# A change to a kernel

A Trainium2 kernel in raw Bass. Each change is traced through the code before it is run; then its result is given, and at the end why.

## The inputs

From the reference program:

~~~python
kernel_name = 'mk_adj_ffn_d1_adj_r2_5cd2df'
~~~

The reference program's inputs, by name, type and shape:

~~~text
x: float32 [8, 1024, 128]
adj: int32 [1024, 1024]
L0_gnn_Wq: float32 [128, 128]
L0_gnn_bq: float32 [128]
L0_gnn_Wk: float32 [128, 128]
L0_gnn_bk: float32 [128]
L0_gnn_Wv: float32 [128, 128]
L0_gnn_bv: float32 [128]
L0_gnn_Wo: float32 [128, 128]
L0_gnn_bo: float32 [128]
L0_gnn_gamma: float32 [128]
L0_gnn_beta: float32 [128]
L0_ffn_Wg: float32 [128, 8]
L0_ffn_bg: float32 [8]
L0_ffn_W1: float32 [8, 128, 256]
L0_ffn_b1: float32 [8, 256]
L0_ffn_W2: float32 [8, 256, 128]
L0_ffn_b2: float32 [8, 128]
~~~

## The kernel

This version passes the check below. Parts that the changes do not touch are left out, as marked.

~~~python
import collections
from contextlib import ExitStack
import numpy as np
import concourse.bass as bass
from concourse import mybir
F32 = mybir.dt.float32
BF16 = mybir.dt.bfloat16
I32 = mybir.dt.int32
U32 = mybir.dt.uint32
ALU = mybir.AluOpType
ACT = mybir.ActivationFunctionType
AXIS = mybir.AxisListType
P = 128
BATCH, SEQ, D = 8, 1024, 128
HEADS, DH = 4, 32
EXPERTS, HIDDEN = 8, 256
BLOCK = 512
TILES = BLOCK // P
TOKENS = BATCH * SEQ
BLOCKS = TOKENS // BLOCK
CHUNKS = SEQ // P
STEPS = BLOCKS * CHUNKS
SQUARES = BLOCK // DH
LN_EPS = 1e-5
SCORE_SCALE = 1.0 / float(np.sqrt(DH))
CLIP = 10.0 * float(np.sqrt(DH))
LAG = 2
E_RING = 3
PARTS = 12
PAIRS = [(a, b) for a in range(EXPERTS) for b in range(a + 1, EXPERTS)]
NP = len(PAIRS)
ROOM = TOKENS // P + 1
SPARE = NP * ROOM
ROW = 260
ID_AT = 2 * D
NOWHERE = 1 << 20
FFN_TILES = (TOKENS + NP * (P - 1)) // P
WAY_IN = HIDDEN + 2
WIDE = WAY_IN + HIDDEN
XT_RING, XN_RING, W_RING, H_RING, O_RING = 9, 3, 3, 3, 6
def sure(v):
    return (v + 1) * TILES - NP * (P - 1) // P
GROUPS = [(12, 0, sure(12)), (14, sure(12), sure(14)), (15, sure(14), FFN_TILES)]
REST = len(GROUPS) - 1
GROUP_OF = {at: g for g, (_, at, _) in enumerate(GROUPS)}
MASKED_AT = GROUPS[REST][1]
LONGEST = max(end - at for _, at, end in GROUPS)
SLOTS = FFN_TILES + 2
SPREAD = [0, 1, 4, 9, 15, 22, 32, 34]
SPAN = SPREAD[-1] + 1
LOWEST = -3.0e38
def code_of(a, b):
    return float(SPREAD[a] + SPREAD[b])
def need(eng, sem, value):
    if value > 0:
        eng.wait_ge(sem, value)
LATE = BLOCKS - 2
def is_block(u):
    return 0 <= u < BLOCKS
def done(u):
    return min(max(u + 1, 0), BLOCKS)
def graph_transformer_layer(nc, x, adjT, wqT, bq, wkT, bk, wvT, bv, woT, bo, gamma, beta,
                            wg, bg, w1, b1T, w2, b2, out):
    ctx = ExitStack()
    with ctx:
        def sb(name, shape, dt=F32):
            return ctx.enter_context(nc.sbuf_tensor(name, shape, dt))
        def sem(name):
            return ctx.enter_context(nc.semaphore(name))
        def sems(name, n):
            return [sem(f"{name}_{k}") for k in range(n)]
        def bank(name, shape):
            return ctx.enter_context(nc.psum_tensor(name, shape, F32))
        x_blocks = x.rearrange("b n d -> (b n) d").rearrange("(v t p) d -> v p t d", t=TILES, p=P)
        out_rows = out.rearrange("b n d -> (b n) d")
        sorted_tiles = nc.dram_tensor("sorted_rows", (SPARE + 1, P, ROW), F32).ap()
# ... lines 77 to 85 left out
        pad_row = sb("pad_row", [P, ROW])
        bound_mem = sb("bound_mem", [P, 2, EXPERTS * WIDE])
        bound, bound_i = (m[:, :, 0:CHUNKS * BLOCK].rearrange("p h (c n) -> p h c n", n=BLOCK)
                          for m in (bound_mem[:], bound_mem[:].bitcast(I32)))
        w_proj = sb("w_proj", [P, 4, D])
        W_Q, W_K, W_V, W_O = range(4)
# ... lines 92 to 99 left out
        gamma_row, beta_row = (rows[:, k:k + 1, :].to_broadcast([P, TILES, D]) for k in range(2))
        wg_in = sb("wg_in", [P, EXPERTS])
        bg_in = sb("bg_in", [P, 1, EXPERTS])
        wg_sb = sb("wg_sb", [P, SPAN])
        bg_row = sb("bg_row", [P, 1, SPAN])
        b2_rep = sb("b2_rep", [P, EXPERTS, D])
        near = sb("near", [P, 6 * SEQ])
        near_u = near[:].bitcast(U32)
# ... lines 108 to 133 left out
        NG = len(GROUPS)
# ... lines 135 to 161 left out
        table = sb("table", [1, FFN_TILES, 4], I32)
# ... lines 163 to 181 left out
        def turned_x2_ps(v):
            return job_ps[1] if v < LATE - 2 else job_ps[0]
        def rank_ps(v):
            return job_ps[0] if v == 12 else job_ps[1]
        def turned_ps(v):
            return job_ps[1] if v == 1 else job_ps[0]
        def k_ps(v):
            return job_ps[1] if v <= 1 else job_ps[0]
        def v_ps(v):
            return job_ps[1] if v == 1 else job_ps[0]
        def q_ps(v):
            return (ctx_ps, job_ps[1], job_ps[0])[min(v, 2)]
        table_ps = [job_ps[0]] + [job_ps[1]] * (len(GROUPS) - 1)
        twice_ps = table_ps[REST][:, 2 * P:2 * P + GROUPS[REST][2] - GROUPS[REST][1]]
        experts, part_flat = bound_mem[:, 0, :], bound_mem[:, 1, :]
        B2_SPAN = (EXPERTS - 1) * WIDE + D
        b2_pair = sb("b2_pair", [P, B2_SPAN])
        xt_at = [6 * SEQ + (k - XT_RING) * ROW for k in range(XT_RING)]
# ... lines 200 to 202 left out
        o_at = [hid_at[-1] + 4 * P + k * D for k in range(O_RING)]
        wc_at = [k * 2 * WAY_IN for k in range(W_RING)]
        x2b_at = [W_RING * 2 * WAY_IN + k * D for k in range(2)]
        x_loaded = sems("x_loaded", 2)
        post_loaded = sems("post_loaded", 2)
# ... lines 208 to 223 left out
        score_ready = sem("score_ready")
        clipped = sem("clipped")
        exp_done = sem("exp_done")
        ctx_ready = sem("ctx_ready")
# ... lines 228 to 243 left out
        gamma_done = sem("gamma_done")
        x2_ready = sem("x2_ready")
        id_ready = sem("id_ready")
        best_ready = sem("best_ready")
        best_at_ready = sem("best_at_ready")
        code_ready = sem("code_ready")
        gates_spread = sem("gates_spread")
        one_hot_ready = sem("one_hot_ready")
        own_rank_ready = sem("own_rank_ready")
        slot_ready = sem("slot_ready")
        scattered = sems("scattered", 3)
        experts_loaded = sem("experts_loaded")
        b2_paired = sem("b2_paired")
        last_scaled = sem("last_scaled")
        n_row_ready = sem("n_row_ready")
        n_col_filled, n_col_ready = sem("n_col_filled"), sem("n_col_ready")
        over_ready, tiles_ready, t_col_ready = sem("over_ready"), sem("tiles_ready"), sem("t_col_ready")
        end_filled, end_ready, begin_ready = sem("end_filled"), sem("end_ready"), sem("begin_ready")
        inside_ready, owner_ready = sem("inside_ready"), sem("owner_ready")
        row_in_ready, row_of_ready = sem("row_in_ready"), sem("row_of_ready")
        ahead_ready, twice_ready, twice_own_ready = sem("ahead_ready"), sem("twice_ready"), sem("twice_own_ready")
        mask_ready, id_masked = sem("mask_ready"), sem("id_masked")
        left_ready, fit_ready, done_ready = sem("left_ready"), sem("fit_ready"), sem("done_ready")
        table_filled, table_ready = sem("table_filled"), sem("table_ready")
        xt_loaded = sems("xt_loaded", XT_RING)
        xt_filled = sem("xt_filled")
        xt_turned = sem("xt_turned")
        w_copied = sem("w_copied")
        hidden_pre = sem("hidden_pre")
        hidden_ready = sem("hidden_ready")
        y_ready = sem("y_ready")
        x2b_ready = sem("x2b_ready")
        o_ready = sem("o_ready")
        out_stored = sems("out_stored", XT_RING)
        both_minus, both_rstd = sem("both_minus_ready"), sem("both_rstd_ready")
        HALF0_D = CHUNKS // 2
        block = ctx.enter_context(nc.Block())
        @block.sync
        def _(sp):
            def row(ap, n, parts=P):
                return ap.rearrange("(a n) -> a n", a=1).to_broadcast([parts, n])
            def column(ap):
                return ap.rearrange("(p a) -> p a", a=1)
            def load_x(v):
                need(sp, ln["1"]["s_out"], v - 1)
                sp.dma_start(x_in[:, v % 2], x_blocks[v]).then_inc(x_loaded[v % 2], 16)
            load_x(0)
            for k, w in enumerate((wqT, wkT, wvT, woT)):
                sp.dma_start(w_proj[:, k, :], w).then_inc(proj_loaded, 16)
            for dst, src in ((bq_sb[:], column(bq)), (bk_sb[:], column(bk)), (bv_sb[:], column(bv)),
                             (bo_sb[:], column(bo))):
                sp.dma_start(dst, src).then_inc(proj_loaded, 16)
            load_x(1)
            by_chunk = adjT.rearrange("(c p) n -> p c n", p=P)
            for half in range(2):
# ... lines 299 to 304 left out
            sp.dma_start(wg_in[:], wg).then_inc(rows_loaded, 16)
            sp.dma_start(bg_in[:, 0, :], row(bg, EXPERTS)).then_inc(rows_loaded, 16)
            sp.dma_start(b2_rep[:], b2.rearrange("(a e) d -> a e d", a=1).to_broadcast([P, EXPERTS, D]))\
                .then_inc(rows_loaded, 16)
            sp.wait_ge(pads_ready, 1)
            sp.dma_start(sorted_tiles[SPARE], pad_row[:]).then_inc(spare_padded, 16)
            def load_post(v):
                need(sp, x2_ready, v - 1)
                sp.dma_start(x_post[:, v % 2], x_blocks[v]).then_inc(post_loaded[v % 2], 16)
            for u in range(BLOCKS):
# ... lines 315 to 318 left out
                if u == 1:
                    sp.dma_start(sorted_tiles[0:SPARE].rearrange("(n r) p d -> r p n d", r=ROOM)[0],
                                 pad_row[:].rearrange("p (a d) -> p a d", a=1).to_broadcast([P, NP, ROW]))\
                        .then_inc(spare_padded, 16)
            sp.wait_ge(clipped, STEPS - CHUNKS)
            wide = experts.rearrange("p (e w) -> p e w", e=EXPERTS)
            sp.dma_start(wide[:, :, 0:HIDDEN], w1.rearrange("e d h -> d e h")).then_inc(experts_loaded, 16)
            for k in range(2):
                sp.dma_start(wide[:, :, WAY_IN + k * D:WAY_IN + (k + 1) * D],
                             w2[:, k * P:(k + 1) * P, :].rearrange("e p d -> p e d")).then_inc(experts_loaded, 16)
            sp.dma_start(wide[:, :, HIDDEN:WAY_IN], b1T.rearrange("p (e k) -> p e k", k=2))\
                .then_inc(experts_loaded, 16)
            sp.wait_ge(spare_padded, 16 * 2)
            sp.wait_ge(q_filled, BLOCKS)
            for i in range(FFN_TILES):
                if i in GROUP_OF:
                    g = GROUP_OF[i]
                    sp.wait_ge(table_ready, g + 1)
                    for k in range(3):
                        sp.wait_ge(scattered[k], 16 * TILES * len(range(k, GROUPS[g][0] + 1, 3)))
                if i == XT_RING:
                    load_post(BLOCKS - 1)
                at = sp.value_load(table[0:1, i, 0:1], min_val=0, max_val=SPARE * P)
                r = i % XT_RING
                need(sp, out_stored[r], 16 * (i // XT_RING))
                sp.dma_start(near[:, xt_at[r]:xt_at[r] + ROW], sorted_rows[bass.ds(at, P), :])\
                    .then_inc(xt_loaded[r], 16)
            for r in range(XT_RING):
                sp.wait_ge(out_stored[r], 16 * len(range(r, FFN_TILES, XT_RING)))
        @block.tensor
        def _(pe):
            def scores(s):
                u, j = divmod(s, CHUNKS)
                if j == 0:
                    pe.wait_ge(q_ready, u + 1)
                if s % (2 * CHUNKS) in (0, CHUNKS // 2):
                    pe.wait_ge(k_ready, u + 1 + j // (CHUNKS // 2))
                need(pe, clipped, s)
                for h in range(HEADS):
                    rows_of = slice(DH * h, DH * (h + 1))
                    ins = pe.matmul(scores_ps[:, h, :], kT[u // 2 % 2][rows_of, j * P:(j + 1) * P],
                                    qT[u % 3][rows_of, :], start=True, stop=True)
                ins.then_inc(score_ready, 1)
# ... lines 362 to 379 left out
            def turn_xn(v):
                pe.wait_ge(ln["1"]["s_out"], v + 1)
                need(pe, one_hot_ready, done(v - 5))
                if v == 1:
                    pe.wait_ge(k_ready, 1)
                if v == 2:
                    pe.wait_ge(v_ready, 1)
                for t in range(TILES):
                    ins = pe.transpose(turned_ps(v)[:, t * P:(t + 1) * P], xn[:, v % 2, t, :], ident[:])
                ins.then_inc(xnT_filled, 1)
            def keys(v):
                if v == 0:
                    pe.wait_ge(xnT_ready, 1)
                    pe.wait_ge(bias_ready, 1)
                else:
                    pe.wait_ge(xnT_bo_ready, v + 1)
                pe.matmul(k_ps(v)[:], w_proj[:, W_K, :], xnT[:, v % 2, :], start=True, stop=True)\
                    .then_inc(k_filled, 1)
            def values(v):
                pe.wait_ge(k_ready, v + 1)
                if v == 0:
                    pe.wait_ge(xnT_bo_ready, 1)
                for t in range(TILES):
                    cols = slice(t * P, (t + 1) * P)
                    ins = pe.matmul(v_ps(v)[:, cols], xnT[:, v % 2, cols], w_proj[:, W_V, :], start=True, stop=True)
                ins.then_inc(v_filled, 1)
            def queries(v):
                need(pe, v_ready, v + 1 if v else 0)
                pe.matmul(q_ps(v)[:], w_proj[:, W_Q, :], xnT[:, v % 2, :], start=True, stop=True)\
                    .then_inc(q_filled, 1)
            def turn_xn2(v):
                if v == 13:
                    pe.wait_ge(table_ready, 1)
                pe.wait_ge(ln["3"]["s_out"], v + 1)
                if v < LATE - 2:
                    need(pe, ranks_ready, done(v - 1))
                for t in range(TILES):
                    ins = pe.transpose(turned_x2_ps(v)[:, t * P:(t + 1) * P], x_rows[:, v % 3, t, 0:D], ident[:])
                ins.then_inc(xn2T_filled, 1)
            def gate(v):
                pe.wait_ge(xn2T_ready, v + 1)
                need(pe, q_ready, done(v + 4))
                if v == 0:
                    pe.wait_ge(gates_spread, 1)
                for t in range(TILES):
                    ins = pe.matmul(job_ps[0][:, t * SPAN:(t + 1) * SPAN], xn2T[:, t * P:(t + 1) * P], wg_sb[:],
                                    start=True, stop=True)
                ins.then_inc(gate_filled, 1)
            def rank(v):
                pe.wait_ge(one_hot_ready, v + 1)
                if v == 15:
                    pe.wait_ge(table_ready, 2)
                if v != 12:
                    need(pe, ln["2"]["s_out"], done(v if v == 13 else v + 1))
                to = rank_ps(v)[:, 0:(TILES + 1) * NP].rearrange("p (t n) -> p t n", n=NP)
                pe.matmul(to[:, 0:TILES, :], tri[:], one_hot[:], start=True, stop=False, skip_group_check=True)
# ... lines 436 to 441 left out
                if v == 0:
                    pe.wait_ge(ranks_begun, 1)
                before = first_rank[0:1] if v == 0 else totals[:, (v - 1) % 2]
                pe.matmul(to[:], one_row[:], before.to_broadcast([1, TILES + 1, NP]), start=False, stop=True,
                          skip_group_check=True).then_inc(rank_filled, 1)
            def project(v, tiles=range(TILES)):
                pe.wait_ge(ctxT_ready, v + 1)
                need(pe, ranks_ready, done(v - 1 if v == 14 else v - 2))
                if v <= LATE - 2:
                    need(pe, xn2T_ready, v)
# ... lines 452 to 461 left out
            def columns(g):
                pe.wait_ge(n_row_ready, g + 1)
                need(pe, table_ready, g)
                if g == 0:
                    pe.wait_ge(one_hot_ready, 13)
                ins = pe.matmul(table_ps[g][0:NP, 0:1], n_row[:, g, :], one_row[:, 0:1], start=True, stop=True)
                if g == 0:
                    for k in range(3):
                        ins = pe.matmul(table_ps[g][0:NP, 1 + k:2 + k], offsets_row[:, k, :], one_row[:, 0:1],
                                        start=True, stop=True)
                ins.then_inc(n_col_filled, 1)
            def ends(g):
                pe.wait_ge(t_col_ready, g + 1)
                pe.matmul(table_ps[g][0:NP, 8:9], tri_pairs[:], t_col[:, g:g + 1], start=True, stop=True)\
                    .then_inc(end_filled, 1)
            def lookup(g):
                n = GROUPS[g][2] - GROUPS[g][1]
                pe.wait_ge(owner_ready, g + 1)
                pe.wait_ge(row_of_ready, g + 1)
                to = table_ps[g][0:1, 16:16 + 4 * n].rearrange("a (k i) -> a k i", k=4)
                if g == REST:
                    pe.wait_ge(twice_own_ready, 1)
                    pe.matmul(twice_ps, all_ones[0:NP, :], twice_own[:, 0:n], start=True, stop=True)
                pe.matmul(to[:, 0, :], one_column[0:NP, 0, 0:1], row_of[:, g, 0:n], start=True, stop=True)
                for k in range(3):
                    ins = pe.matmul(to[:, 1 + k, :], offsets[:, k:k + 1], owner[:, g, 0:n], start=True, stop=True)
                ins.then_inc(table_filled, 1)
            def turn_tile(i):
                r = i % XT_RING
                pe.wait_ge(xt_loaded[r], 16 * (i // XT_RING + 1))
                need(pe, xt_turned, i - 1)
                if i == 0:
                    pe.wait_ge(clipped, STEPS)
                pe.transpose(scores_ps[:, 2 + i % 2, 0:P], near[:, xt_at[r]:xt_at[r] + D], ident[:])\
                    .then_inc(xt_filled, 1)
            def first_product(i):
                pe.wait_ge(xt_turned, i + 1)
                need(pe, hidden_ready, 4 * (i - 1))
                xT = e_flat[:, xT_at[i % XN_RING]:xT_at[i % XN_RING] + P]
                for k in range(4):
                    if k % 2 == 0:
                        pe.wait_ge(w_copied, 2 * i + 1 + k // 2)
                    at = wc_at[i % W_RING] + k // 2 * WAY_IN + k % 2 * P
                    ins = pe.matmul(scores_ps[:, i % 2, k * P:(k + 1) * P], part_flat[:, at:at + P], xT,
                                    start=True, stop=True)
                ins.then_inc(hidden_pre, 1)
            ways_out = {}
            def load_ways_out(i):
                if i in GROUP_OF:
                    pe.wait_ge(table_ready, GROUP_OF[i] + 1)
                if i == 0:
                    pe.wait_ge(experts_loaded, 16 * 4)
                _, ways_out[i] = nc.values_load_multi_w_load_instructions(
                    table[0:1, i, 1:3], engines=(mybir.EngineType.PE,), min_val=0, max_val=(EXPERTS - 1) * WIDE,
                    skip_runtime_bounds_check_because="a tile has one pair or none, and these are its constants")
            def second_product(i):
                to = (ctx_ps, z_ps)[i % 2][:, 0:D]
                need(pe, o_ready, i - 1)
                if i == 0:
                    pe.wait_ge(ctx_turned, STEPS)
                if i == 1:
                    pe.wait_ge(z_turned, BLOCKS)
                for k in range(4):
                    pe.wait_ge(hidden_ready, 4 * i + k + 1)
                    h_at = hid_at[i % H_RING] + k * P
                    w_out = experts[:, WAY_IN + k % 2 * D:WAY_IN + k % 2 * D + (EXPERTS - 1) * WIDE + D]
                    ins = pe.matmul(to, e_flat[:, h_at:h_at + P], w_out[:, bass.ds(ways_out[i][k // 2], D)],
                                    start=k == 0, stop=k == 3)
                ins.then_inc(y_ready, 1)
            pe.wait_ge(ident_ready, 1)
            pe.wait_ge(proj_loaded, 16 * 8)
# ... lines 533 to 536 left out
            for u in range(BLOCKS):
                for j in range(CHUNKS):
# ... lines 539 to 563 left out
                    if j == 0 and not last and is_block(u - 3):
                        turn_xn2(u - 3)
                    if j == (0 if last else 1) and is_block(u - 3):
                        gate(u - 3)
                    if u < LATE and j == 2 and is_block(u - 2):
# ... lines 569 to 577 left out
                    if j == 7 and u > 0 and is_block(u + 2):
                        queries(u + 2)
                    if j == (1 if last else 5) and is_block(u - 3):
                        rank(u - 3)
                    if last and j == 3:
# ... lines 583 to 589 left out
            for k in range(SLOTS):
                if k < FFN_TILES:
                    turn_tile(k)
                if k < LAG:
                    context(STEPS - LAG + k)
                if k == 0:
                    gate(13)
# ... lines 597 to 617 left out
                if k >= 2:
                    load_ways_out(k - 2)
                if 1 <= k <= FFN_TILES:
                    first_product(k - 1)
                if k == 2:
# ... lines 623 to 632 left out
        def _(act):
            def exponentials(s):
                act.wait_ge(clipped, s + 1)
                every = e[:, s % E_RING]
                nc.scalar.activation(every, every, ACT.Exp, scale=SCORE_SCALE).then_inc(exp_done, 1)
            def normalise(l, v, dst, src):
                act.wait_ge(l["s_shift"], v + 1)
                for t in range(TILES):
                    ins = nc.scalar.activation(dst[:, t, :], src[:, t, :], ACT.Identity, bias=l["shift"][:, t, :],
                                               scale=l["rstd"][:, t, :])
                ins.then_inc(l["s_out"], 1)
            def normalise_x(v):
                need(act, xnT_filled, v - 1)
                normalise(ln["1"], v, xn[:, v % 2], x_in[:, v % 2])
            def normalise_proj(v):
                need(act, x2_ready, v)
                normalise(ln["2"], v, n2, job_ps[1][:].rearrange("p (t d) -> p t d", d=D))
            def normalise_x2(v):
                normalise(ln["3"], v, x_rows[:, v % 3, :, 0:D], x_rows[:, v % 3, :, D:2 * D])
            def drain_xnT(v):
                act.wait_ge(xnT_filled, v + 1)
                nc.scalar.activation(xnT[:, v % 2, :], turned_ps(v)[:], ACT.Copy).then_inc(xnT_ready, 1)
                need(act, proj_filled, done(v - 4))
                if v == 0:
                    act.wait_ge(bias_ready, 1)
                nc.scalar.activation(xnT_bo[:, v % 4, :], turned_ps(v)[:], ACT.Identity, bias=bo_all[:, 0:1])\
                    .then_inc(xnT_bo_ready, 1)
            def drain_k(v):
                act.wait_ge(k_filled, v + 1)
                need(act, clipped, CHUNKS * 2 * (v // 2 - 1))
                nc.scalar.activation(kT[v // 2 % 2][:, v % 2 * BLOCK:(v % 2 + 1) * BLOCK], k_ps(v)[:], ACT.Identity,
                                     bias=bk_sb[:, 0:1]).then_inc(k_ready, 1)
            def drain_v(v):
                act.wait_ge(v_filled, v + 1)
                need(act, ctx_ready, CHUNKS * 2 * (v // 2 - 1))
                nc.scalar.activation(v_sb[v // 2 % 2][:, v % 2 * TILES:(v % 2 + 1) * TILES, :],
                                     v_ps(v)[:].rearrange("p (t d) -> p t d", d=D), ACT.Copy).then_inc(v_ready, 1)
            def drain_q(v):
                act.wait_ge(q_filled, v + 1)
                need(act, clipped, CHUNKS * (v - 2))
                nc.scalar.activation(qT[v % 3], q_ps(v)[:], ACT.Identity, bias=bq_sb[:, 0:1])\
                    .then_inc(q_ready, 1)
            def drain_xn2T(v):
                act.wait_ge(xn2T_filled, v + 1)
                need(act, gate_filled, v)
                nc.scalar.activation(xn2T[:], turned_x2_ps(v)[:], ACT.Copy).then_inc(xn2T_ready, 1)
            def drain_turned(i):
                act.wait_ge(xt_filled, i + 1)
                need(act, hidden_pre, i - XN_RING + 1)
                at = xT_at[i % XN_RING]
                nc.scalar.activation(e_flat[:, at:at + P], scores_ps[:, 2 + i % 2, 0:P], ACT.Copy)\
                    .then_inc(xt_turned, 1)
            def gelus(i):
                need(act, y_ready, i - H_RING + 1)
                act.wait_ge(hidden_pre, i + 1)
                for k in range(4):
                    bias_at = wc_at[i % W_RING] + k // 2 * WAY_IN + HIDDEN + k % 2
                    h_at = hid_at[i % H_RING] + k * P
                    nc.scalar.activation(e_flat[:, h_at:h_at + P], scores_ps[:, i % 2, k * P:(k + 1) * P], ACT.Gelu,
                                         bias=part_flat[:, bias_at:bias_at + 1]).then_inc(hidden_ready, 1)
            act.wait_ge(half_ready, 1)
            nc.scalar.activation(minus_one[:], minus_half[:], ACT.Copy, scale=2.0).then_inc(one_ready, 1)
            act.wait_ge(proj_loaded, 16 * 8)
            act.wait_ge(ident_ready, 1)
            normalise_x(0)
            drain_xnT(0)
            drain_k(0)
            drain_q(0)
            normalise_x(1)
            drain_v(0)
            for u in range(BLOCKS):
                for j in range(CHUNKS):
                    s = u * CHUNKS + j
                    exponentials(s)
                    if u == 0:
                        if j == 1:
                            drain_xnT(1)
                            normalise_x(2)
                        if j == 2:
                            drain_k(1)
# ... lines 713 to 721 left out
                        if j == 7:
                            drain_q(2)
                    if j == 0 and u < BLOCKS - 1 and is_block(u - 3):
                        drain_xn2T(u - 3)
                    if j == 1 and u > 0 and is_block(u + 2):
                        normalise_x(u + 2)
                    if j == 3 and u > 0 and is_block(u + 2):
                        drain_xnT(u + 2)
                    if j == 3 and is_block(u - 2):
                        normalise_proj(u - 2)
                    if j == 4 and u > 0 and is_block(u + 2):
                        drain_k(u + 2)
                    if j == 6 and u > 0 and is_block(u + 2):
                        drain_v(u + 2)
                    if j == 7 and u > 0 and is_block(u + 2):
                        drain_q(u + 2)
                    if j == 6 and is_block(u - 2):
                        normalise_x2(u - 2)
                    if j == 7 and u >= LATE:
                        drain_xn2T(u - 2)
            for k in range(SLOTS):
                if k == 0:
                    act.wait_ge(z_added, STEPS - 1)
                if k == E_RING - 1:
                    act.wait_ge(z_added, STEPS)
                if k < FFN_TILES:
                    drain_turned(k)
                if k == 6:
                    normalise_proj(14)
                if k == 9:
                    normalise_x2(14)
                if k == 10:
                    drain_xn2T(14)
                    normalise_proj(15)
                if k == 14:
                    normalise_x2(15)
                if k == 20:
                    drain_xn2T(15)
                if 1 <= k <= FFN_TILES:
                    gelus(k - 1)
        @block.vector
        def _(dve):
            def begin_statistics(l, v, src):
                need(dve, l["s_out"], v)
                for t in range(TILES):
                    ins = dve.bn_stats(l["stats"][:, t, :], src[:, t, :])
                ins.then_inc(l["s_stats"], 1)
            def end_statistics(l, v):
                dve.wait_ge(l["s_stats"], v + 1)
                for t in range(TILES):
                    ins = dve.bn_aggr(l["mv"][:, t, 0:2], l["stats"][:, t, :])
                ins.then_inc(l["s_mv"], 1)
                dve.wait_ge(l["s_mv"], v + 1)
                if v == 0:
                    dve.wait_ge(ident_ready, 1)
                dve.tensor_reduce(l["var"][:, :, 0], l["mv"][:, :, 1:3], AXIS.X, ALU.add).then_inc(l["s_var"], 1)
            def statistics(l, v, src):
                begin_statistics(l, v, src)
                end_statistics(l, v)
            def prepare_bound(half, c):
                dve.wait_ge(adj_loaded[2 * half + c // 4], 16)
                dve.tensor_scalar(bound[:, half, c, :], bound_i[:, half, c, :], 0.0, 2 * CLIP, ALU.not_equal, ALU.mult)\
                    .then_inc(bound_raw_d, 1)
                dve.wait_ge(bound_raw_d, c + 1)
                dve.tensor_scalar(bound[:, half, c, :], bound[:, half, c, :], CLIP, None, ALU.subtract)\
                    .then_inc(bound_d, 1)
            def clip(s):
                u, j = divmod(s, CHUNKS)
                if (u == 0 and j < HALF0_D) or (u == 1 and j >= HALF0_D):
                    dve.wait_ge(bound_d, j + 1)
                elif u <= 1:
                    dve.wait_ge(bound_p, j - HALF0_D + 1 if u == 0 else HALF0_D + j + 1)
                need(dve, z_added, s - E_RING + 1)
                to = bound[:, u % 2, j:j + 1, :].to_broadcast([P, HEADS, BLOCK])
                dve.wait_ge(score_ready, s + 1)
                dve.scalar_tensor_tensor(out=e[:, s % E_RING], in0=scores_ps[:], scalar=-CLIP, in1=to,
                                         op0=ALU.max, op1=ALU.min).then_inc(clipped, 1)
            def turn(s):
                dve.wait_ge(ctx_ready, s + 1)
                u, j = divmod(s - PARTS, CHUNKS)
                if u >= 0:
                    need(dve, ctx_added, (CHUNKS - 1) * u + max(j, 1))
                dve.transpose(ctx_part[:, s % PARTS, :, :].rearrange("p a b -> p (a b)"), ctx_ps[:])\
                    .then_inc(ctx_turned, 1)
            def invert_sums(v):
                dve.wait_ge(z_added, CHUNKS * (v + 1))
                dve.transpose(z_part[:].rearrange("p a b -> p (a b)"), z_ps[:]).then_inc(z_turned, 1)
                dve.wait_ge(z_turned, v + 1)
                need(dve, ctx_scaled, CHUNKS // 2 * (v - 1))
                dve.reciprocal(z_inv[:, v % 2].rearrange("p k s a -> p s (k a)"), z_part[:, :, 0:CHUNKS])\
                    .then_inc(z_inverted, 1)
            def scale_last(j):
                at = (CHUNKS * (BLOCKS - 1) + j) % PARTS
                pair = ctx_part[:, at:at + 2]
                dve.wait_ge(z_inverted, BLOCKS)
                dve.wait_ge(ctx_turned, STEPS)
                dve.tensor_tensor(pair, pair, z_inv[:, (BLOCKS - 1) % 2, j:j + 2].to_broadcast([P, 2, SQUARES, DH]),
                                  ALU.mult).then_inc(last_scaled, 1)
            def add_last(j):
                v = BLOCKS - 1
                to, at = ctx_sum[:, v % 2], (CHUNKS * v + j) % PARTS
                dve.wait_ge(last_scaled, j // 2 + 1)
                if j == 1:
                    need(dve, ctxT_ready, v - 1)
                    first = ctx_part[:, at - 1]
                else:
                    dve.wait_ge(ctx_added, (CHUNKS - 1) * v + j - 1)
                    first = to
                dve.tensor_tensor(to, first, ctx_part[:, at], ALU.add).then_inc(ctx_added, 1)
            def turn_sum(v):
                dve.wait_ge(ctx_added, (CHUNKS - 1) * (v + 1))
                need(dve, proj_filled, v)
                dve.transpose(ctxT[:], ctx_sum[:, v % 2].rearrange("p a b -> p (a b)")).then_inc(ctxT_ready, 1)
# ... lines 835 to 855 left out
            def place(v):
                dve.wait_ge(rank_filled, v + 1)
                ranks = rank_ps(v)[:, 0:(TILES + 1) * NP].rearrange("p (t n) -> p t n", n=NP)
                dve.tensor_tensor(own_rank[:], ranks[:, 0:TILES, :], one_hot[:], ALU.mult).then_inc(own_rank_ready, 1)
                dve.tensor_copy(totals[:, v % 2, 0, :], ranks[0:1, TILES, :]).then_inc(ranks_ready, 1)
                dve.wait_ge(own_rank_ready, v + 1)
                if v >= 2:
                    dve.wait_ge(scattered[(v - 2) % 3], 16 * TILES * ((v - 2) // 3 + 1))
                with nc.allow_low_precision(reason="a slot is a whole number below 2**24"):
                    dve.tensor_reduce(slot[:, v % 2, :], own_rank[:], AXIS.X, ALU.add).then_inc(slot_ready, 1)
            def sum_biases(a):
                if a == 0:
                    dve.wait_ge(rows_loaded, 16 * 5)
                at, n = PAIRS.index((a, a + 1)), EXPERTS - 1 - a
                dve.tensor_tensor(b2_pair[:, at * D:(at + n) * D].rearrange("p (n d) -> p n d", d=D),
                                  b2_rep[:, a + 1:EXPERTS, :], b2_rep[:, a:a + 1, :].to_broadcast([P, n, D]),
                                  ALU.add).then_inc(b2_paired, 1)
            def count_rows(g):
                v = GROUPS[g][0]
                last = totals[:, v % 2, 0, :]
                dve.wait_ge(ranks_ready, v + 1)
                dve.tensor_tensor(n_row[:, g, :], last, first_rank[0:1, 0, :], ALU.subtract).then_inc(n_row_ready, 1)
            def count_tiles(g):
                one = slice(g, g + 1)
                dve.wait_ge(n_col_filled, g + 1)
                if g == 0:
                    dve.tensor_copy(offsets[:], table_ps[g][0:NP, 1:4])
                dve.tensor_copy(n_col[:, one], table_ps[g][0:NP, 0:1]).then_inc(n_col_ready, 1)
                dve.wait_ge(n_col_ready, g + 1)
                kind, less = (1, ALU.is_lt) if g == REST else (0, ALU.is_le)
                dve.tensor_scalar(back_col[:, one], n_col[:, one], float(P), None, ALU.subtract)
                dve.tensor_scalar(over[:, g, :], edge[:, kind, :], n_col[:, one], None, less).then_inc(over_ready, 1)
                dve.wait_ge(over_ready, g + 1)
                dve.tensor_reduce(tiles_col[:, one], over[:, g, :], AXIS.X, ALU.add).then_inc(tiles_ready, 1)
                dve.wait_ge(tiles_ready, g + 1)
                need(dve, done_ready, g)
                dve.tensor_tensor(t_col[:, one], tiles_col[:, one], done_col[:, one], ALU.subtract)\
                    .then_inc(t_col_ready, 1)
            def pick(g):
                one, n = slice(g, g + 1), GROUPS[g][2] - GROUPS[g][1]
                dve.wait_ge(end_filled, g + 1)
                dve.tensor_copy(end_col[:, one], table_ps[g][0:NP, 8:9]).then_inc(end_ready, 1)
                dve.wait_ge(end_ready, g + 1)
                dve.tensor_tensor(begin_col[:, one], end_col[:, one], t_col[:, one], ALU.subtract)\
                    .then_inc(begin_ready, 1)
                dve.tensor_scalar(inside[:, g, 0:n], count_f[:, 0:n], end_col[:, one], None, ALU.is_lt)\
                    .then_inc(inside_ready, 1)
                dve.wait_ge(begin_ready, g + 1)
                dve.wait_ge(inside_ready, g + 1)
                dve.scalar_tensor_tensor(out=owner[:, g, 0:n], in0=count_f[:, 0:n], scalar=begin_col[:, one],
                                         in1=inside[:, g, 0:n], op0=ALU.is_ge, op1=ALU.mult)
                dve.tensor_scalar(from_col[:, one], done_col[:, one], begin_col[:, one], float(P), ALU.subtract, ALU.mult)\
                    .then_inc(owner_ready, 1)
                dve.wait_ge(owner_ready, g + 1)
                if g == REST:
                    dve.tensor_scalar(ahead_col[:], from_col[:, one], back_col[:, one], None, ALU.subtract)\
                        .then_inc(ahead_ready, 1)
                dve.tensor_scalar(row_in[:, g, 0:n], edge[:, 1, 0:n], from_col[:, one], back_col[:, one],
                                  ALU.add, ALU.min).then_inc(row_in_ready, 1)
                if g == REST:
# ... lines 916 to 922 left out
                    dve.wait_ge(twice_ready, 1)
                    dve.tensor_tensor(twice_own[:, 0:n], twice[:, 0:n], owner[:, g, 0:n], ALU.mult)\
                        .then_inc(twice_own_ready, 1)
                if g < REST:
                    dve.tensor_scalar(left_col[:, one], begin_col[:, one], -1.0, float(n), ALU.mult, ALU.add)\
                        .then_inc(left_ready, 1)
                    dve.wait_ge(left_ready, g + 1)
                    dve.scalar_tensor_tensor(out=fit_col[:, one], in0=left_col[:, one], scalar=0.0, in1=t_col[:, one],
                                             op0=ALU.max, op1=ALU.min).then_inc(fit_ready, 1)
                    dve.wait_ge(fit_ready, g + 1)
                    dve.tensor_tensor(done_col[:, g + 1:g + 2], done_col[:, one], fit_col[:, one], ALU.add)\
                        .then_inc(done_ready, 1)
            def write_table(g):
                at, end = GROUPS[g][1:]
                n = end - at
                dve.wait_ge(table_filled, g + 1)
                of = table_ps[g][0:1, 16:16 + 4 * n].rearrange("a (k i) -> a k i", k=4)
                dve.tensor_scalar(table[:, at:end, 0], of[:, 0, :], float(SPARE * P), None, ALU.add)
                if g == REST:
                    dve.tensor_scalar(mask[:, 0:n], twice_ps, row_number[:], float(NOWHERE), ALU.is_gt, ALU.mult)\
                        .then_inc(mask_ready, 1)
                dve.tensor_copy(table[:, at:end, 1:4].rearrange("a i k -> a k i"), of[:, 1:4, :])\
                    .then_inc(table_ready, 1)
            offsets_of = {}
            def load_offsets(i):
                if i in GROUP_OF:
                    dve.wait_ge(table_ready, GROUP_OF[i] + 1)
                _, offsets_of[i] = nc.values_load_multi_w_load_instructions(
                    table[0:1, i, 1:4], engines=(mybir.EngineType.DVE,), min_val=0, max_val=(EXPERTS - 1) * WIDE,
                    skip_runtime_bounds_check_because="a tile has one pair or none, and these are its constants")
            def copy_weights(i):
                if i == 0:
                    dve.wait_ge(clipped, STEPS)
                    dve.wait_ge(experts_loaded, 16 * 4)
                need(dve, y_ready, i - W_RING + 1)
                for k in range(2):
                    at = wc_at[i % W_RING] + k * WAY_IN
                    dve.tensor_copy(part_flat[:, at:at + WAY_IN], experts[:, bass.ds(offsets_of[i][k], WAY_IN)])\
                        .then_inc(w_copied, 1)
            def add_bias(i):
                x2_at, at = xt_at[i % XT_RING] + D, x2b_at[i % 2]
                dve.wait_ge(xt_filled, i + 1)
                need(dve, o_ready, i - 1)
                if i == 0:
                    dve.wait_ge(b2_paired, EXPERTS - 1)
                dve.tensor_tensor(part_flat[:, at:at + D], near[:, x2_at:x2_at + D],
                                  b2_pair[:, bass.ds(offsets_of[i][2], D)], ALU.add).then_inc(x2b_ready, 1)
            def finish(i):
                dve.wait_ge(y_ready, i + 1)
                dve.wait_ge(x2b_ready, i + 1)
                if i >= O_RING:
                    dve.wait_ge(out_stored[(i - O_RING) % XT_RING], 16 * ((i - O_RING) // XT_RING + 1))
                at = o_at[i % O_RING]
                dve.tensor_tensor(e_flat[:, at:at + D], (ctx_ps, z_ps)[i % 2][:, 0:D],
                                  part_flat[:, x2b_at[i % 2]:x2b_at[i % 2] + D], ALU.add).then_inc(o_ready, 1)
            def statistics_x(v):
                dve.wait_ge(x_loaded[v % 2], 16 * (v // 2 + 1))
                statistics(ln["1"], v, x_in[:, v % 2])
            statistics_x(0)
            dve.wait_ge(bias_filled, 1)
            dve.scalar_tensor_tensor(out=bo_all[:], in0=job_ps[1][:, 0:1], scalar=float(CHUNKS), in1=bo_sb[:],
# ... lines 984 to 987 left out
            for u in range(BLOCKS):
                for j in range(CHUNKS):
# ... lines 990 to 997 left out
                    if j == 0 and is_block(u - 2):
                        turn_sum(u - 2)
                    if j == (2 if u < LATE else 3 if u == LATE else 0) and is_block(u - 3):
                        if u == 3:
                            dve.wait_ge(rows_loaded, 16 * 5)
                            dve.wait_ge(consts_ready, 1)
                        choose(u - 3)
                    if j == (3 if u < LATE else 2) and is_block(u - 2):
                        dve.wait_ge(proj_filled, u - 1)
                        statistics(ln["2"], u - 2, job_ps[1][:].rearrange("p (t d) -> p t d", d=D))
                    if j == 1 and is_block(u - 1):
                        invert_sums(u - 1)
                    if j == 4 and is_block(u + 3):
                        dve.wait_ge(x_loaded[(u + 3) % 2], 16 * ((u + 3) // 2 + 1))
                        begin_statistics(ln["1"], u + 3, x_in[:, (u + 3) % 2])
                    if j == 5 and is_block(u + 3):
                        end_statistics(ln["1"], u + 3)
                    if j == (6 if u < LATE else 5) and is_block(u - 2):
                        dve.wait_ge(x2_ready, u - 1)
                        statistics(ln["3"], u - 2, x_rows[:, (u - 2) % 3, :, D:2 * D])
                    if j == (7 if u < LATE else 6 if u == LATE else 2) and is_block(u - 3):
                        place(u - 3)
                    if u == 1 and j < EXPERTS - 1:
                        sum_biases(j)
                    if u == BLOCKS - 1:
                        if j == 2:
                            count_rows(0)
                        if j == 3:
                            count_tiles(0)
                        if j == 4:
                            pick(0)
                        if j == 5:
                            write_table(0)
            proj_rows = job_ps[1][:].rearrange("p (t d) -> p t d", d=D)
            load_offsets(0)
            for k in range(SLOTS):
                if k == 7:
                    turn_sum(15)
                if k < FFN_TILES:
                    copy_weights(k)
                if k == 1:
                    turn(STEPS - 2)
                    choose(13)
                if k == 2:
                    turn(STEPS - 1)
                    invert_sums(15)
                if k + 1 < FFN_TILES:
                    load_offsets(k + 1)
                if k == 2:
                    turn_sum(14)
                    place(13)
                if k == 3:
                    dve.wait_ge(proj_filled, 15)
                    statistics(ln["2"], 14, proj_rows)
                    scale_last(0)
                if k == 4:
                    scale_last(2)
                    add_last(1)
                if k == 5:
                    scale_last(4)
                    add_last(3)
                if k == 6:
                    scale_last(6)
                    add_last(5)
                if k == 7:
                    dve.wait_ge(x2_ready, 15)
# ... lines 1064 to 1104 left out
        def _(pool):
# ... lines 1106 to 1151 left out
            def prepare_bound(half, c):
                n = c - HALF0_D if half == 0 else HALF0_D + c
                pool.wait_ge(adj_loaded[2 * half + c // 4], 16)
                nc.gpsimd.tensor_scalar(bound[:, half, c, :], bound_i[:, half, c, :], 0.0, -2 * CLIP, ALU.is_equal, ALU.mult)\
                    .then_inc(bound_raw_p, 1)
                pool.wait_ge(bound_raw_p, n + 1)
                nc.gpsimd.tensor_scalar(bound[:, half, c, :], bound[:, half, c, :], CLIP, None, ALU.add)\
                    .then_inc(bound_p, 1)
# ... lines 1160 to 1173 left out
            def root(l, v):
                pool.wait_ge(l["s_var"], v + 1)
                need(pool, l["s_out"], v)
                pool.wait_ge(one_ready, 1)
                roots[l["name"]] += 1
                nc.gpsimd.tensor_tensor(l["minus"][:], l["mv"][:, :, 0:1], minus_one[:, 0:TILES], ALU.mult)\
                    .then_inc(l["s_minus"], 1)
                nc.gpsimd.tensor_tensor(l["rstd"][:], l["var"][:], minus_half[:, 0:TILES], ALU.pow)\
                    .then_inc(l["s_rstd"], 1)
                pool.wait_ge(l["s_minus"], roots[l["name"]])
                pool.wait_ge(l["s_rstd"], roots[l["name"]])
                nc.gpsimd.tensor_tensor(l["shift"][:], l["minus"][:], l["rstd"][:], ALU.mult).then_inc(l["s_shift"], 1)
            def scatter(v, tiles=range(TILES)):
                pool.wait_ge(slot_ready, v + 1)
                pool.wait_ge(ln["3"]["s_out"], v + 1)
                pool.wait_ge(id_ready, v + 1)
                for t in tiles:
                    nc.gpsimd.indirect_dma_start(
                        out=sorted_rows, out_offset=bass.IndirectOffsetOnAxis(ap=slot[:, v % 2, t:t + 1], axis=0),
                        in_=x_rows[:, v % 3, t, :], in_offset=None).then_inc(scattered[v % 3], 16)
            def add_residual(v):
                if v >= 3:
                    pool.wait_ge(scattered[v % 3], 16 * TILES * (v // 3))
                nc.gpsimd.iota(x_rows_u[:, v % 3, :, ID_AT:ID_AT + 1], [[P, TILES], [1, 1]], base=v * BLOCK,
                               channel_multiplier=1).then_inc(id_ready, 1)
                pool.wait_ge(ln["2"]["s_out"], v + 1)
                nc.gpsimd.tensor_tensor(n2[:], n2[:], gamma_row, ALU.mult).then_inc(gamma_done, 1)
                pool.wait_ge(gamma_done, v + 1)
                pool.wait_ge(beta_added, v + 1)
                nc.gpsimd.tensor_tensor(x_rows[:, v % 3, :, D:2 * D], n2[:], x_post[:, v % 2], ALU.add)\
                    .then_inc(x2_ready, 1)
            def add_beta(v):
                pool.wait_ge(post_loaded[v % 2], 16 * (v // 2 + 1))
                nc.gpsimd.tensor_tensor(x_post[:, v % 2], x_post[:, v % 2], beta_row, ALU.add).then_inc(beta_added, 1)
            def scale(v, j):
                if j == 0:
                    pool.wait_ge(z_inverted, v + 1)
                    pool.wait_ge(ctx_turned, CHUNKS * (v + 1))
                at = (CHUNKS * v + j) % PARTS
                pair = ctx_part[:, at:at + 2]
                nc.gpsimd.tensor_tensor(pair, pair, z_inv[:, v % 2, j:j + 2].to_broadcast([P, 2, SQUARES, DH]),
                                        ALU.mult).then_inc(ctx_scaled, 1)
            def add_context(v, j):
                to, at = ctx_sum[:, v % 2], (CHUNKS * v + j) % PARTS
                pool.wait_ge(ctx_scaled, CHUNKS // 2 * v + j // 2 + 1)
                if j == 1:
                    need(pool, ctxT_ready, v - 1)
                    first = ctx_part[:, at - 1]
                else:
                    pool.wait_ge(ctx_added, (CHUNKS - 1) * v + j - 1)
                    first = to
                nc.gpsimd.tensor_tensor(to, first, ctx_part[:, at], ALU.add).then_inc(ctx_added, 1)
            def mask_id(i):
                r, of = i % XT_RING, i - MASKED_AT
                if of == 0:
                    pool.wait_ge(mask_ready, 1)
                pool.wait_ge(xt_loaded[r], 16 * (i // XT_RING + 1))
                id_u = near_u[:, xt_at[r] + ID_AT:xt_at[r] + ID_AT + 1]
                nc.gpsimd.tensor_tensor(id_u, id_u, mask[:, of:of + 1], ALU.add).then_inc(id_masked, 1)
            def store(i):
                pool.wait_ge(o_ready, i + 1)
                need(pool, id_masked, i - MASKED_AT + 1)
                r = i % XT_RING
                at, id_at = o_at[i % O_RING], xt_at[r] + ID_AT
                nc.gpsimd.indirect_dma_start(
                    out=out_rows, out_offset=bass.IndirectOffsetOnAxis(ap=near_u[:, id_at:id_at + 1], axis=0),
                    in_=e_flat[:, at:at + D], in_offset=None, bounds_check=TOKENS - 1, oob_is_err=False)\
                    .then_inc(out_stored[r], 16)
# ... lines 1242 to 1320 left out
def kernel(x, adj, L0_gnn_Wq, L0_gnn_bq, L0_gnn_Wk, L0_gnn_bk, L0_gnn_Wv, L0_gnn_bv, L0_gnn_Wo, L0_gnn_bo,
# ... lines 1322 to 1331 left out
    for name, value in laid.items():
        a = np.ascontiguousarray(value)
        arrays[f"in_{name}"] = a
        args.append(nc.dram_tensor(f"in_{name}", a.shape, mybir.dt.from_np(a.dtype), kind="ExternalInput").ap())
    out = nc.dram_tensor("out", (BATCH, SEQ, D), F32, kind="ExternalOutput").ap()
# ... lines 1337 to 1340 left out
~~~

## The check

Each version is built for the chip and then run in the instruction-level simulator with its race detector on. The run must end, and the outputs must be finite and agree with the reference within bounds. A version can fail by a data race, a semaphore race, a deadlock, NaN or inf, wrong values, a read of memory that it has not written, or a refusal by the build. The simulator fills memory that was never written with NaN and refuses most reads of bytes that still belong to an earlier tile.

## Change 1, to the kernel above

~~~diff
--- before.py
+++ after.py
@@ -38,6 +38,7 @@
 WAY_IN = HIDDEN + 2
 WIDE = WAY_IN + HIDDEN
 XT_RING, XN_RING, W_RING, H_RING, O_RING = 9, 3, 3, 3, 6
+COPIED_ACT = 12
 def sure(v):
     return (v + 1) * TILES - NP * (P - 1) // P
 GROUPS = [(12, 0, sure(12)), (14, sure(12), sure(14)), (15, sure(14), FFN_TILES)]
@@ -682,6 +683,23 @@
                 at = xT_at[i % XN_RING]
                 nc.scalar.activation(e_flat[:, at:at + P], scores_ps[:, 2 + i % 2, 0:P], ACT.Copy)\
                     .then_inc(xt_turned, 1)
+            ways_in = {}
+            def load_ways_in(i):
+                if i in GROUP_OF:
+                    act.wait_ge(table_ready, GROUP_OF[i] + 1)
+                _, ways_in[i] = nc.values_load_multi_w_load_instructions(
+                    table[0:1, i, 1:3], engines=(mybir.EngineType.Activation,), min_val=0,
+                    max_val=(EXPERTS - 1) * WIDE,
+                    skip_runtime_bounds_check_because="a tile has one pair or none, and these are its constants")
+            def copy_weights(i):
+                if i == 0:
+                    act.wait_ge(clipped, STEPS)
+                    act.wait_ge(experts_loaded, 16 * 4)
+                need(act, y_ready, i - W_RING + 1)
+                for k in range(2):
+                    at = wc_at[i % W_RING] + k * WAY_IN
+                    nc.scalar.activation(part_flat[:, at:at + WAY_IN], experts[:, bass.ds(ways_in[i][k], WAY_IN)],
+                                         ACT.Copy).then_inc(w_copied, 1)
             def gelus(i):
                 need(act, y_ready, i - H_RING + 1)
                 act.wait_ge(hidden_pre, i + 1)
@@ -746,6 +764,9 @@
                     act.wait_ge(z_added, STEPS)
                 if k < FFN_TILES:
                     drain_turned(k)
+                if k < COPIED_ACT:
+                    load_ways_in(k)
+                    copy_weights(k)
                 if k == 6:
                     normalise_proj(14)
                 if k == 9:
@@ -951,9 +972,6 @@
                     table[0:1, i, 1:4], engines=(mybir.EngineType.DVE,), min_val=0, max_val=(EXPERTS - 1) * WIDE,
                     skip_runtime_bounds_check_because="a tile has one pair or none, and these are its constants")
             def copy_weights(i):
-                if i == 0:
-                    dve.wait_ge(clipped, STEPS)
-                    dve.wait_ge(experts_loaded, 16 * 4)
                 need(dve, y_ready, i - W_RING + 1)
                 for k in range(2):
                     at = wc_at[i % W_RING] + k * WAY_IN
@@ -1033,7 +1051,7 @@
             for k in range(SLOTS):
                 if k == 7:
                     turn_sum(15)
-                if k < FFN_TILES:
+                if COPIED_ACT <= k < FFN_TILES:
                     copy_weights(k)
                 if k == 1:
                     turn(STEPS - 2)
~~~

### Trace

1. The hunks in order.
 - Constant `COPIED_ACT = 12`.
 - The ACT block gains `load_ways_in(i)`, which reads `table[0:1, i, 1:3]` into ACT registers, and `copy_weights(i)`. The latter waits on `clipped`, `experts_loaded` and `y_ready`, reads `experts`, writes `part_flat` at `wc_at[i % 3]`, and increments `w_copied` twice.
 - The ACT slot loop calls both for k < 12, after `drain_turned(k)`.
 - The DVE `copy_weights` loses its `i == 0` waits on `clipped` and `experts_loaded`.
 - The DVE slot loop calls `copy_weights(k)` only for 12 <= k < FFN_TILES.

2. Constants. 28*127 = 3556, so `FFN_TILES` = (8192+3556)//128 = 91. `sure(12)` = 52-27 = 25 and `sure(14)` = 33. `GROUP_OF` has keys 0, 25 and 33. ACT handles tiles 0..11, so only key 0 matters there: `act.wait_ge(table_ready, 1)`. All 25 entries of group 0 are published by the `table_ready` increment of `write_table(0)`. One point there: the `table[:, at:end, 0]` write carries no increment of its own, but ACT reads columns 1:3, written by the instruction that does carry it. The table read closes.

3. Operands of the new ACTIVATE. Source is SBUF `experts[:, ds(reg, 258)]`, destination SBUF fp32, function Copy. The Trainium skill's ScalarE page has copies running on that engine and Copy-type filler in the table sets. `ways_in[i]` is filled by `load_ways_in(k)` directly before `copy_weights(k)`, two values, indexed k = 0, 1. The highest start is 7*514 = 3598; plus 258 is 3856, inside 8*514 = 4112. Legal.

4. First trip, i = 0 on ACT. Does the write into `part_flat` (the second half of `bound_mem`) collide with old readers of `bound`? `act.wait_ge(clipped, STEPS)` closes that: all clips are complete. `act.wait_ge(experts_loaded, 16 * 4)` covers the four loads. For i = 0..2, `need(act, y_ready, i-2)` is void, and the three slots are fresh.

5. Middle trip, i = 5, slot 5 % 3 = 2, last used by tile 2. `need(act, y_ready, 3)` means `second_product(2)` is complete. That followed `hidden_ready` 12, so `gelus(2)` has read its bias column, and `first_product(2)` is finished. No overwrite hazard. Does `gelus(5)` read bias before the ACT copy lands? `act.wait_ge(hidden_pre, 6)` follows `first_product(5)`, which waited `w_copied` 11 and 12. While ACT is the only incrementer, those counts mean tile 5's copies. Ordered.

6. The removed DVE waits. What else on DVE leaned on them? `add_bias(0)` writes `part_flat` at `x2b_at[0]`; it waits `xt_filled` 1, and `turn_tile(0)` has `pe.wait_ge(clipped, STEPS)`. That covers the old clips. The first DVE copy, tile 12, has `y_ready` 10, reached only through PE, which waited `experts_loaded` in `load_ways_out(0)`. The removed waits are replaced.

7. Could ACT now stall in a cycle? `copy_weights(k)` on ACT wants `y_ready` k-2, i.e. `second_product(k-3)`. Its `hidden_ready` comes from `gelus(k-3)`, issued in ACT slot k-2, earlier. Its `w_copied` comes from ACT slot k-3. `o_ready` k-4 comes from DVE, which no longer copies here. Printed lines show no cycle. The PE and DVE slot placement of `project(15)`, `turn_xn2(14)` and others is partly left out, so those are not followed.

8. The handover, tiles 9..13, with `w_copied` shared. Does a count on `w_copied` still name one tile? The consumer is `pe.wait_ge(w_copied, 2 * i + 1 + k // 2)`: tile 10 waits 21 and 22, tile 11 waits 23 and 24, tile 12 waits 25 and 26. Counts 1..24 should come from ACT, 25 on from DVE.
 What holds DVE's first copy behind ACT's last? In DVE `copy_weights(12)` the only wait is `need(dve, y_ready, 10)`. `y_ready` 10 means `second_product(9)` is complete, hence `first_product(9)`, hence `w_copied` >= 20: ACT tiles 0..9. Nothing about tiles 10 and 11.

9. Can other printed waits supply the missing order? `load_offsets(12)`, issued in slot 11, waits nothing, as 12 is not in `GROUP_OF`. `add_bias(11)`, if already issued, waits `xt_filled` 12; `turn_tile(11)` waits `xt_turned` 10, which is ACT's drain of tile 9, issued before ACT's copies 9, 10 and 11. `finish(9)` would wait `y_ready` 10 again. The DVE calls of `add_bias` and `finish` lie in left-out lines; a wait there on later ACT work is not visible. A chain through ln "2" or ln "3" of block 15 could at most reach ACT slot 10's `normalise_proj(15)`, since ACT's next layer-norm work is `normalise_x2(15)` in slot 14; slot 10 is still before copy 11.

10. Worked schedule. PE ends `second_product(9)`: `y_ready` = 10, `w_copied` = 20. ACT may have copies 10 or 11 unfinished. DVE proceeds with tile 12 into slot 12 % 3 = 0, whose old owner, tile 9, is finished, so the memory itself is free. DVE increments `w_copied` to 21 and 22. PE's waits for tile 10 pass. `first_product(10)` then reads slot 1 at `wc_at[1]`, where tile 7's weights may still stand or ACT is writing. If copy 10 is done but copy 11 is not, the same happens with 23 and 24 and slot 2.
 So wait values 21..24 can be met by increments of either engine. The engines run unsynchronised except through semaphores, as the Trainium skill's architecture page says, so ACT being usually ahead orders nothing. `bound_d` and `bound_p` show the separate-counter form for split work; here there is one counter.

11. Later trips. Tile 13 on DVE has `y_ready` 11, so `w_copied` was at least 22 by count alone; tile 14 similarly. From tile 15 on, only DVE is left, after ACT's copies are long issued. Tile 90: slot 0, `y_ready` 88, waits 181 and 182; total 182 = 24 + 158. The totals agree, so no hang by a short count.

12. Weighing. The table, register range, ring reuse and the removed waits all close. The fault is at the handover: DVE's increments for tile 12 are unordered with ACT's for tiles 10 and 11 on `w_copied`, and PE's waits cannot tell them apart. The memory race on `wc_at[1]` and `wc_at[2]`, and any wrong values, follow only from that ambiguous wait. The forecast is a semaphore race on `w_copied`, reported by the detector even where timing would keep the numbers right.

Verdict before the run: it fails with a semaphore race (chance of passing: 8 in 100).

### Result

The version failed with a semaphore race.

~~~text
SemaphoreRace: DVE (I-12680) increments semaphore 223:w_copied from 24 to 25 and is not ordered after PE (I-4761)'s wait for it >= 23, which can be met by Activation (I-9793) (incremented it to 23) and also by this update: on hardware the wait may pass after either.
~~~

## Trying a fix

Steps 8 to 10 found it. PE's `>= 23` is tile 11's first wait; ACT made 23; DVE's 24 to 25 is tile 12's first copy. A separate counter `w_copied_d` cures it without making DVE wait on ACT, whose slots may need left-out DVE work.

~~~diff
--- before.py
+++ after.py
@@ -271,4 +271,5 @@
         xt_turned = sem("xt_turned")
         w_copied = sem("w_copied")
+        w_copied_d = sem("w_copied_d")
         hidden_pre = sem("hidden_pre")
         hidden_ready = sem("hidden_ready")
@@ -500,7 +501,8 @@
                 need(pe, hidden_ready, 4 * (i - 1))
                 xT = e_flat[:, xT_at[i % XN_RING]:xT_at[i % XN_RING] + P]
+                copied, since = (w_copied, 0) if i < COPIED_ACT else (w_copied_d, COPIED_ACT)
                 for k in range(4):
                     if k % 2 == 0:
-                        pe.wait_ge(w_copied, 2 * i + 1 + k // 2)
+                        pe.wait_ge(copied, 2 * (i - since) + 1 + k // 2)
                     at = wc_at[i % W_RING] + k // 2 * WAY_IN + k % 2 * P
                     ins = pe.matmul(scores_ps[:, i % 2, k * P:(k + 1) * P], part_flat[:, at:at + P], xT,
@@ -977,5 +979,5 @@
                     at = wc_at[i % W_RING] + k * WAY_IN
                     dve.tensor_copy(part_flat[:, at:at + WAY_IN], experts[:, bass.ds(offsets_of[i][k], WAY_IN)])\
-                        .then_inc(w_copied, 1)
+                        .then_inc(w_copied_d, 1)
             def add_bias(i):
                 x2_at, at = xt_at[i % XT_RING] + D, x2b_at[i % 2]
~~~

Each counter now has one incrementing engine. ACT takes `w_copied` to 24; DVE takes `w_copied_d` to 2 * 79 = 158, and tile 90 waits for 2 * 78 + 1 and then 158. Slot reuse at tile 12 still follows from `y_ready` 10, which implies ACT's count 20. The risks are one more semaphore and a use of `w_copied` in a left-out line; `w_copied` has number 223 of 256, so room is likely. Chance of passing: 90 in 100.

The patched version passed the check.

The pass confirms that splitting the counter removes the race in the simulator; the patched version was not run on a chip. The patch cures the fault: in the printed lines each counter has one incrementing engine. It adds no wait and keeps ACT's 12 tiles of copies. That ACT's "slots may need left-out DVE work" rests on lines that are not printed, and the pass does not test it.

## Why change 1 failed

The rule is that an increment which a `>=` wait did not count is safe if it is ordered after that wait, or after the increments that the wait counted. On one shared counter, `need(dve, y_ready, i - W_RING + 1)` put DVE's first copy neither after PE's waits for tile 11 nor after ACT's increments for it. Before the change DVE alone incremented `w_copied`, and its queue kept the counts in tile order.

A chip can be harmed: the Trainium skill's architecture page says engines are ordered by semaphores alone. On the printed waits, PE could multiply with an old or half-written ring slot (not run).

The trace in hindsight. Step 8 decided it in what it says of tile 11, which `y_ready` 10 does not cover. But step 8 is false where it says that `y_ready` 10 tells nothing about tile 10. `second_product(9)` uses `ways_out[9]`, which `load_ways_out(9)` fills directly before `first_product(10)`. So `first_product(10)` stands earlier in PE's queue, and the count is at least 22.

Step 10 is false for 21 and 22 for the same reason: at `y_ready` 10 the count cannot be 20, and ACT has already met PE's waits for tile 10. Only 23 and 24, with slot 2, are open to DVE's increments, so step 12 is also wrong to include tile 10 and `wc_at[1]`.

The stale weights that step 10 forecasts were not seen for tile 11: in the run ACT had reached 24 before DVE's increment. The patched version bears out that the table loads, ring reuse and removed waits of steps 2 to 6 hold in the simulator.

To carry over. When part of a loop's producing work moves to a second engine but keeps one counting semaphore with `>=` waits, check at the handover that the new engine's first increment is ordered after every wait meant for the other engine's last increments, or after those increments themselves.
